# A change to a kernel

A Trainium2 kernel in raw Bass. Each change is traced through the code before it is run; then its result is given, and at the end why.

## The inputs

From the reference program:

~~~python
kernel_name = 'mk_xattn_ffn_d2_seqx_r4_fc6c06'
~~~

The reference program's inputs, by name, type and shape:

~~~text
x: float32 [128, 128, 256]
ctx_1024: float32 [128, 128, 256]
mask_1x1xSxS2_ik1: int32 [1, 1, 128, 128]
L0_xattn_w_q: float32 [256, 256]
L0_xattn_b_q: float32 [256]
L0_xattn_w_k: float32 [256, 256]
L0_xattn_b_k: float32 [256]
L0_xattn_w_v: float32 [256, 256]
L0_xattn_b_v: float32 [256]
L0_xattn_w_o: float32 [256, 256]
L0_xattn_b_o: float32 [256]
L0_ffn_Wg: float32 [256, 8]
L0_ffn_bg: float32 [8]
L0_ffn_W1: float32 [8, 256, 1024]
L0_ffn_b1: float32 [8, 1024]
L0_ffn_W2: float32 [8, 1024, 256]
L0_ffn_b2: float32 [8, 256]
L1_xattn_Wv: float32 [16, 16]
L1_xattn_Wk: float32 [16, 16]
L1_xattn_Wq: float32 [16, 16]
L1_xattn_Wo: float32 [256, 256]
L1_xattn_bo: float32 [256]
L1_ffn_W_fc: float32 [1024, 256]
L1_ffn_W_proj: float32 [256, 1024]
~~~

## The kernel

This version passes the check below. Parts that the changes do not touch are left out, as marked.

~~~python
from contextlib import ExitStack
import concourse.bass as bass
from concourse import mybir
F32 = mybir.dt.float32
F16 = mybir.dt.float16
BF16 = mybir.dt.bfloat16
I32 = mybir.dt.int32
U32 = mybir.dt.uint32
ALU = mybir.AluOpType
ACT = mybir.ActivationFunctionType
AX = mybir.AxisListType
P = 128
S = 128
D = 256
KB = D // P
HEADS = 16
DK = D // HEADS
PAIR = 2
QB = HEADS // 2
EXP = 8
HID = 1024
HB = HID // P
EPS = 1e-5
LN_X, CTX_X, W_X, QK_X, Y_X, H_X = 10, 6, 8, 6, 6, 6
# ... lines 25 to 40 stand in the diff
    def __init__(self, sem, per=1, count=None):
        self.sem, self.per, self.count = sem, per, count
    def wait(self, eng, unit, k=None):
        k = self.per if k is None else k
        v = unit.no * self.per + k
        if unit.static:
            if self.count is not None:
                v = min(v, self.count * self.per)
            if v <= 0:
                return
        eng.wait_ge(self.sem, v)
class DmaSig:
    def __init__(self, sems, n=1):
        self.sems, self.n = sems, n
    def inc(self, dma, unit):
        dma.then_inc(self.sems[unit.slot], 16)
    def wait(self, eng, unit):
        if unit.static and unit.no < 0:
            return
        eng.wait_ge(self.sems[unit.slot], (unit.turn + 1) * (16 * self.n))
# ... lines 61 to 80 stand in the diff
        for lag, task in tasks:
            if s - lag < count:
                task(Unit(0, s - lag))
# ... lines 84 to 103 stand in the diff
    def sb(self, name, shape, dt):
        return self.ctx.enter_context(self.nc.sbuf_tensor(f"{self.stage}_{name}", shape, dt))
    def ps(self, name):
        return self.ctx.enter_context(self.nc.psum_tensor(f"{self.stage}_{name}", [P, 512], F32))
    def sem(self, name):
        self.whole.sems.append(self.nc.alloc_semaphore(name=f"{self.stage}_{name}"))
        return self.whole.sems[-1]
# ... lines 111 to 113 left out
    def sig(self, name, per=1, count=None):
        return Sig(self.sem(name), per, count)
    def dsig(self, name, n=1):
        return DmaSig([self.sem(f"{name}_a"), self.sem(f"{name}_b")], n)
def three_passes(eng, out, l_hi, l_lo, r_hi, r_lo, start, stop):
    eng.matmul(out, l_hi, r_hi, start=start, stop=False)
    eng.matmul(out, l_hi, r_lo, start=False, stop=False)
    return eng.matmul(out, l_lo, r_hi, start=False, stop=stop)
def constants(nc, k, io):
    c = {}
    c["ident"] = k.sb("ident", [P, P], F32)
    c["identb"] = k.sb("identb", [P, P], BF16)
    c["sel"] = k.sb("sel", [P, HEADS, P], BF16)
    c["ones10"] = k.sb("ones10", [2, D], F16)
    c["ones6"] = k.sb("ones6", [2, D], F16)
    c["minus_half"] = k.sb("minus_half", [P, PAIR], F32)
    s = k.sem("s_const")
    with nc.Block() as block:
        @block.gpsimd
        def _(g):
# ... lines 134 to 141 left out
            for m in ("ident", "identb"):
                g.affine_select(out=c[m][:, :], in_=c[m][:, :], compare_op=ALU.not_equal, fill=1.0,
                                base=0, pattern=[[-1, P]], channel_multiplier=1).then_inc(s, 1)
# ... lines 145 to 153 left out
def prepare_weights(nc, k, c, mats, rows):
    out = {}
    jobs = []
    for name, w, tr in mats:
        n_out, n_in = (w.shape[0], w.shape[1]) if tr else (w.shape[1], w.shape[0])
        hi = k.sb(f"{name}_hi", [P, n_in // P, n_out], F16)
        lo = k.sb(f"{name}_lo", [P, n_in // P, n_out], F16)
# ... lines 161 to 163 left out
    with ExitStack() as tmp:
        kk = Kit(nc, tmp, f"{k.stage}_tmp", k.whole)
        bank = [kk.ps(f"prep_ps{i}") for i in range(2)]
# ... lines 167 to 191 left out
        with nc.Block() as block:
# ... lines 193 to 217 left out
            def _(act):
                act.wait_ge(s_ld, 16 * len(loads))
                for n, (kind, raw, ib, ob, nb, hi, lo, _l) in enumerate(ordered):
# ... lines 221 to 223 left out
                    else:
                        src = raw[:, ib, :]
                    act.activation(hi, src, ACT.Copy, scale=p2(W_X)).then_inc(s_hi, 1)
                for name, b in rows:
                    raw, parts, dst = rrow[name]
                    act.activation(parts[:, 0, :], raw[:, :], ACT.Copy, scale=p2(W_X)).then_inc(s_hi, 1)
            @block.vector
            def _(v):
                v.wait_ge(s_ld, 16 * len(loads))
                for n, (kind, raw, ib, ob, nb, hi, lo, _l) in enumerate(ordered):
                    v.wait_ge(s_hi, n + 1)
                    src = bank[n % 2][:, 0:nb * P] if kind == "t" else raw[:, ib, :]
                    v.scalar_tensor_tensor(out=lo, in0=src, scalar=p2(W_X), in1=hi, op0=ALU.mult,
                                           op1=ALU.subtract).then_inc(s_lo, 1)
                for n, (name, b) in enumerate(rows):
                    raw, parts, dst = rrow[name]
# ... lines 240 to 244 left out
class Norm:
# ... lines 246 to 251 left out
        self.xn = [k.sb(f"{name}_xn{i}", [P, PAIR, D], F32) for i in range(2)]
        self.s_st = k.sig(f"{name}_s_st", PAIR)
        self.s_mv = k.sig(f"{name}_s_mv", PAIR)
        self.s_ve = k.sig(f"{name}_s_ve")
# ... lines 256 to 266 left out
    def rstd(self, g, u):
        s = u.slot
        self.s_mv.wait(g, u)
        self.s_xn.wait(g, u.back(2))
        settle(g, self.ticks_g)
        g.tensor_scalar(self.ve[s][:, :], self.mv[s][:, :, 1], EPS, p2(-2 * LN_X), ALU.add,
                        ALU.mult).then_inc(self.s_ve.sem, 1)
        self.s_ve.wait(g, u)
        g.tensor_tensor(self.rs[s][:, :], self.ve[s][:, :], self.c["minus_half"][:, :],
                        ALU.pow).then_inc(self.s_rs.sem, 1)
    def apply(self, v, u, x):
        s = u.slot
        self.s_rs.wait(v, u)
        for a in range(PAIR):
            v.tensor_scalar(self.xn[s][:, a, :], x[:, a, :], self.mv[s][:, a, 0:1],
                            self.rs[s][:, a:a + 1], ALU.subtract, ALU.mult).then_inc(self.s_xn.sem, 1)
def transpose_pair(pe, bank, x, ident):
    for kb in range(KB):
        for a in range(PAIR):
# ... lines 286 to 291 stand in the diff
    units = n_seq // PAIR
    exp_scale = p2(-2 * QK_X) * (DK ** -0.5 if first else D ** -0.5)
    x_in, x_out, h_out = (io["x"], io["x1"], io["h"]) if first else (io["x2"], io["x3"], io["h3"])
    ctx = ExitStack()
# ... lines 296 to 310 stand in the diff
        mT = two("mT", [P, PAIR, S], BF16)
        pt = [k.sb(f"pt{i}", [P, CH, S], F32) for i in range(4)]
        yE = two("yE", [P, PAIR, 512], F32)
        rec = two("rec", [P, PAIR, HEADS], F32)
        yn = two("yn", [P, PAIR, D], F32)
        yT = two("yT", [P, 2, KB, PAIR * S], F16)
        x1 = two("x1", [P, PAIR, D], F32)
        hT = two("hT", [P, 2, KB, PAIR * S], F16)
# ... lines 319 to 321 left out
        qkd = [nc.dram_tensor(f"qk_scratch{int(first)}{i}", (4, D, PAIR * S), F16, kind="Internal").ap() for i in range(2)]
        ring = [k.ps(f"ring{i}") for i in range(3)]
        sb_ = [k.ps(f"score{i}") for i in range(2)]
# ... lines 325 to 353 stand in the diff
        with nc.Block() as block:
            @block.sync
            def _(sp):
                def load(u):
                    s = u.slot
                    ln0.s_xn.wait(sp, u.back(2))
                    d_x.inc(sp.dma_start(xin[s][:, :, :], xv[u.no]), u)
                    (s_tc if first else s_ve).wait(sp, u.back(2))
                    d_c.inc(sp.dma_start(cin[s][:, :, :], cv[u.no]), u)
                def store_x1(u):
                    s_x1.wait(sp, u)
                    d_x1.inc(sp.dma_start(x1v[u.no], x1[u.slot][:, :, :]), u)
                def store_h(u):
                    s_hl.wait(sp, u)
                    s_hh.wait(sp, u)
                    d_h.inc(sp.dma_start(h_out[u.no], hT[u.slot][:, :, :, :]), u)
                def reload_x(u):
                    s_x1.wait(sp, u.back(2))
                    d_xr.inc(sp.dma_start(xr[u.slot][:, :, :], xv[u.no]), u)
                def store_ct(u):
                    s_cl.wait(sp, u)
# ... lines 375 to 400 stand in the diff
                    d_h.wait(sp, last)
                    if first:
                        d_ct.wait(sp, last)
                if first:
                    sp.wait_ge(s_idx, 1)
                    sp.dma_start(idx_d, i8[0:n_seq, 0:2]).then_inc(s_idxd, 16)
# ... lines 407 to 417 stand in the diff
                    s_mx.wait(p, u)
                    s_mt.wait(p, u.back(2))
                    settle(p, ticks_g)
                    part = [m3[s][:, :, 16 * i:16 * i + 16] for i in range(PARTS)]
# ... lines 422 to 429 left out
                    then(p.tensor_tensor(nm[s][:, :, :], nm[s][:, :, :], part[0], ALU.subtract))
                    then(p.tensor_copy(part[1], nm[s][:, :, :]))
                    then(p.tensor_tensor(nm[s][:, :, :], nm[s][:, :, :], part[1], ALU.subtract))
                    then(p.tensor_copy(part[2], nm[s][:, :, :]))
# ... lines 434 to 461 stand in the diff
                            three_passes(pe, o, hi[:, kb, mb * P:(mb + 1) * P], lo[:, kb, mb * P:(mb + 1) * P],
                                         x[:, 0, kb, :], x[:, 1, kb, :], kb == 0, False)
                        m = pe.matmul(o, w[bias][:, mb * P:(mb + 1) * P], ones[:, :], start=False, stop=True)
# ... lines 465 to 471 stand in the diff
                        m = three_passes(pe, ring[2][:, kb * 256:(kb + 1) * 256], hi[:, 0, :], lo[:, 0, :],
                                         x[:, 0, kb, :], x[:, 1, kb, :], True, True)
# ... lines 474 to 480 stand in the diff
                        for kb in range(KB):
                            three_passes(pe, o, x[:, 0, kb, at], x[:, 1, kb, at], hi[:, kb, :], lo[:, kb, :],
                                         kb == 0, False)
                        m = pe.matmul(o, ones[:, 0:S], w[bias][:, :], start=False, stop=True)
# ... lines 485 to 500 stand in the diff
                    rows = slice(64 * hh, 64 * hh + 3 * DK)
# ... lines 502 to 513 stand in the diff
                                          skip_group_check=True)
                        m.then_inc(s_s.sem, 1)
# ... lines 516 to 523 stand in the diff
                def score_t(n):
                    a, ch = n // CHUNKS, n % CHUNKS
                    hh, g4 = ch // 2, ch % 2
                    rows = slice(64 * hh, 64 * hh + 3 * DK)
                    at = slice(a * S, (a + 1) * S)
                    def go(u):
                        s_e.wait(pe, u, n - 1)
                        s_mte.wait(pe, u)
# ... lines 532 to 538 stand in the diff
                                      skip_group_check=True)
                        for j in range(CH):
                            m = pe.matmul(o[:, j, :], c["sel"][rows, 8 * hh + 4 * g4 + j, :], mT[u.slot][rows, a, :],
                                          start=False, stop=j == CH - 1, skip_group_check=True)
                        m.then_inc(s_st.sem, 1)
                    return go
                def av(n):
                    a, ch = n // CHUNKS, n % CHUNKS
                    hh, g4 = ch // 2, ch % 2
                    def go(u):
                        s_e.wait(pe, u, n + 1)
                        if n == 0:
                            s_ve.wait(pe, u)
                        if ch == 0:
# ... lines 553 to 589 stand in the diff
                        at = slice(a * S, (a + 1) * S)
                        for kb in range(KB):
                            three_passes(pe, out, hT[u.slot][:, 0, kb, at], hT[u.slot][:, 1, kb, at], hi[:, kb, :],
# ... lines 593 to 640 stand in the diff
                        s_st.wait(act, u, n + 1)
                        s_av.wait(act, u, n - 3)
                        act.activation(pt[n % 4][:, :, :], tb[n % 2][:, :].rearrange("p (j n) -> p j n", j=CH),
                                       ACT.Exp, scale=exp_scale).then_inc(s_e.sem, 1)
                    return go
                def copy_y(a):
                    def go(u):
                        s_av.wait(act, u, CHUNKS * (a + 1))
                        s_yt.wait(act, u.back(2), a + 1)
                        act.activation(yE[u.slot][:, a, :], avb[:, :], ACT.Copy).then_inc(s_ye.sem, 1)
                    return go
                def copy_gate(u):
                    s_g.wait(act, u)
# ... lines 654 to 686 stand in the diff
                def norm0(u):
                    s_tx.wait(v, u.back(2))
                    ln0.apply(v, u, xin[u.slot])
                def add_x(u):
                    s_o.wait(v, u)
# ... lines 692 to 698 stand in the diff
                    s_x1.wait(v, u)
                    ln1.stats(v, u, x1[u.slot])
                def norm1(u):
                    s_t1.wait(v, u.back(2))
                    ln1.apply(v, u, x1[u.slot])
                def row_max(n):
                    a, ch = n // CHUNKS, n % CHUNKS
                    def go(u):
                        s_s.wait(v, u, n + 1)
                        if n == 0:
                            s_m3.wait(v, u.back(2))
                        v.tensor_reduce(mx[u.slot][:, a, CH * ch:CH * ch + CH],
                                        sb_[n % 2][:, :].rearrange("p (j n) -> p j n", j=CH), AX.X,
                                        ALU.max).then_inc(s_mx.sem, 1)
                    return go
                def norm_y(a):
# ... lines 715 to 722 stand in the diff
                        v.tensor_tensor(yn[u.slot][:, a, :].rearrange("p (b hh d) -> p hh b d", hh=2, d=DK),
                                        y[:, :, 0:DK].rearrange("p (hh b) d -> p hh b d", hh=2),
                                        r.to_broadcast([P, 2, QB, DK]), ALU.mult).then_inc(s_yn.sem, 1)
                    return go
                def top(u):
                    s_gl.wait(v, u)
                    s_gt.wait(v, u.back(2))
                    settle(v, ticks_v)
                    for a in range(PAIR):
                        v.max(g8[u.slot][:, a, :], gl[u.slot][:, a, :]).then_inc(s_g8.sem, 1)
                    s_g8.wait(v, u)
# ... lines 734 to 744 stand in the diff
        e = kk.sb("gate_e", [P, n_seq], F32)
        d = kk.sb("gate_d", [P, n_seq], F32)
        s = kk.sem("s_gate")
        with nc.Block() as block:
            @block.vector
            def _(v):
                v.tensor_tensor(d[:, :], top[:, :, 1], top[:, :, 0], ALU.subtract).then_inc(s, 1)
# ... lines 752 to 756 left out
                v.tensor_scalar(gate[:, :, 0], d[:, :], p2(-H_X - W_X), None, ALU.mult).then_inc(s, 1)
                v.wait_ge(s, 5)
                v.tensor_tensor(gate[:, :, 1], gate[:, :, 0], e[:, :], ALU.mult).then_inc(s, 1)
            @block.scalar
            def _(act):
                act.wait_ge(s, 1)
                act.activation(e[:, :], d[:, :], ACT.Exp).then_inc(s, 1)
def prepare_experts(nc, k, c, io, idx_d, n_seq):
# ... lines 765 to 772 left out
    with ExitStack() as tmp:
        kk = Kit(nc, tmp, f"{k.stage}_expert", k.whole)
        raw = [kk.sb(f"expert_raw{i}", [P, KB * HID], F32) for i in range(3)]
        b1r = kk.sb("b1_raw", [EXP * HB, P], F32)
        bank = kk.ps("b1_ps")
        s_ld = [kk.sem(f"expert_ld{i}") for i in range(3)]
        s_hi, s_lo, s_b, s_t, s_i = (kk.sem(f"expert_{x}") for x in ("hi", "lo", "b", "t", "i"))
        def view(i, name):
            return raw[i % 3][:, :].rearrange("p (b n) -> p b n", b=KB if name == "w1" else HB)
        with nc.Block() as block:
            @block.sync
            def _(sp):
# ... lines 785 to 792 left out
            def _(pe):
# ... lines 794 to 796 left out
            def _(act):
# ... lines 798 to 801 left out
            def _(v):
# ... lines 803 to 810 left out
def experts(nc, k0, c, w, io, n_seq, gate):
    units = n_seq // PAIR
    NC = PAIR * 2 * 2
    with ExitStack() as ctx:
        k = Kit(nc, ctx, f"{k0.stage}_loop", k0.whole)
        two = lambda name, shape, dt: [k.sb(f"{name}{i}", shape, dt) for i in range(2)]
        hT = two("moe_h", [P, 2, KB, PAIR * S], F16)
# ... lines 818 to 820 left out
        NH = 4
        hf = [k.sb(f"hf{i}", [P, 4, S], F32) for i in range(NH)]
        hh = [k.sb(f"hh{i}", [P, 4, S], F16) for i in range(NH)]
# ... lines 824 to 826 left out
        d_h, d_x, d_o = k.dsig("m_h"), k.dsig("m_x"), k.dsig("m_o")
# ... lines 828 to 957 left out
        kk = Kit(nc, tmp, f"{k.stage}_shared", k.whole)
        bd = [kk.sb(f"bd{i}", [P, P], F32) for i in range(3)]
        wo = kk.sb("wo_raw2", [P, KB, D], F32)
# ... lines 961 to 964 left out
        s_z, s_ld, s_mk, s_pe, s_v, s_a = (kk.sem(f"sh_{x}") for x in ("z", "ld", "mk", "pe", "v", "a"))
# ... lines 966 to 1013 left out
                v.scalar_tensor_tensor(out=w["wo"][1][:, :, :], in0=v4(b3[:, :]), scalar=p2(W_X),
                                       in1=w["wo"][0][:, :, :], op0=ALU.mult, op1=ALU.subtract)
# ... lines 1016 to 1018 left out
F_X = 4
def spiking(nc, k0, c, w, io, n_seq):
    units = n_seq // PAIR
    NC = HB // 2
# ... lines 1023 to 1025 left out
        two = lambda name, shape, dt: [k.sb(f"{name}{i}", shape, dt) for i in range(2)]
        hT = two("sp_h", [P, 2, KB, PAIR * S], F16)
# ... lines 1028 to 1037 left out
        d_h, d_x, d_o = k.dsig("p_h"), k.dsig("p_x"), k.dsig("p_o")
        s_m1, s_r, s_q, s_hi, s_lo, s_m2 = (k.sig(f"p_{n}", NC) for n in "m1 r q hi lo m2".split())
# ... lines 1040 to 1108 left out
                def copy_y(u):
                    s_m2.wait(act, u)
                    s_out.wait(act, u.back(2))
                    act.activation(y[u.slot][:, :, :], yb[u.slot][:, :].rearrange("p (a n) -> p a n", a=PAIR), ACT.Copy,
                                   scale=p2(-F_X - W_X)).then_inc(s_y.sem, 1)
# ... lines 1114 to 1165 left out
def build(nc, io, n_seq=128):
    with ExitStack() as ctx:
        k = Kit(nc, ctx, "all")
        c = constants(nc, k, io)
        for name in ("x1", "x2", "x3"):
            io[name] = nc.dram_tensor(f"{name}_scratch", (n_seq, S, D), F32, kind="Internal").ap()
        for name in ("h", "h3"):
            io[name] = nc.dram_tensor(f"{name}_scratch", (n_seq // PAIR, P, 2, KB, PAIR * S), F16, kind="Internal").ap()
        io["ct"] = nc.dram_tensor("ct_scratch", (n_seq // PAIR, 2, D, PAIR * S), F16, kind="Internal").ap()
        idx_d = nc.dram_tensor("idx_scratch", (n_seq, 2), U32, kind="Internal").ap()
        top = k.sb("top", [P, n_seq, 2], F32)
        gate = k.sb("gate", [P, n_seq, 2], F32)
# ... lines 1178 to 1204 left out
def kernel(**inputs):
# ... lines 1206 to 1209 left out
    arrays, io = {}, {}
    short = {"ctx_1024": "ctx", "mask_1x1xSxS2_ik1": "mask"}
    for name, value in inputs.items():
# ... lines 1213 to 1217 left out
        io[key] = nc.dram_tensor(f"in_{key}", a.shape, mybir.dt.from_np(a.dtype), kind="ExternalInput").ap()
    n_seq = io["x"].shape[0]
    io["out"] = nc.dram_tensor("out_x", tuple(io["x"].shape), F32, kind="ExternalOutput").ap()
# ... lines 1221 to 1223 left out
~~~

## The check

Each version is built for the chip and then run in the instruction-level simulator with its race detector on. The run must end, and the outputs must be finite and agree with the reference within bounds. A version can fail by a data race, a semaphore race, a deadlock, NaN or inf, wrong values, a read of memory that it has not written, or a refusal by the build. The simulator fills memory that was never written with NaN and refuses most reads of bytes that still belong to an earlier tile.

## Change 1, to the kernel above

~~~diff
--- before.py
+++ after.py
@@ -25,16 +25,16 @@
 PARTS = 3
 CHUNKS = 4
 CH = 4
+LOOP = 4
 def p2(e):
     return float(2.0 ** e)
 class Unit:
     def __init__(self, base, off):
         self.base, self.off = base, off
-        self.slot = off % 2
-        static = isinstance(base, int)
-        self.no = 2 * base + off if static else base * 2 + off
-        self.turn = base + off // 2
-        self.static = static
+        self.slot, self.slot4 = off % 2, off % 4
+        self.static = isinstance(base, int)
+        self.no = base * LOOP + off
+        self.turn = base * (LOOP // 2) + off // 2
     def back(self, lag):
         return Unit(self.base, self.off - lag)
 class Sig:
@@ -61,20 +61,20 @@
 def settle(eng, ticks):
     eng.sem_inc(ticks, 1)
 def run_steps(eng, tasks, count, depth):
-    peel = depth + 2 + depth % 2
+    peel = -(-(depth + 2) // LOOP) * LOOP
     if count <= peel:
         for s in range(count + depth):
             for lag, task in tasks:
                 if 0 <= s - lag < count:
                     task(Unit(0, s - lag))
         return
-    assert count % 2 == 0
+    assert count % LOOP == 0
     for s in range(peel):
         for lag, task in tasks:
             if s - lag >= 0:
                 task(Unit(0, s - lag))
-    with eng.Fori(peel // 2, count // 2) as i:
-        for k in range(2):
+    with eng.Fori(peel // LOOP, count // LOOP) as i:
+        for k in range(LOOP):
             for lag, task in tasks:
                 task(Unit(i, k - lag))
     for s in range(count, count + depth):
@@ -84,20 +84,17 @@
 class Bank:
     def __init__(self, users, count):
         self.users, self.count = users, count
-    def wait(self, eng, n, unit):
-        step_off = unit.off + self.users[n][0]
-        for d in range(1, 1 + 8 * len(self.users)):
-            m = n - d
-            lag, freed, k = self.users[m % len(self.users)]
-            if lag == 9999:
-                continue
-            before = Unit(unit.base, step_off + m // len(self.users) - lag)
+        self.at = {u[0]: i for i, u in enumerate(users)}
+    def wait(self, eng, name, unit):
+        n = self.at[name]
+        step = unit.off + self.users[n][1]
+        for m in range(n - 1, n - 1 - 8 * len(self.users), -1):
+            _, lag, freed, k = self.users[m % len(self.users)]
+            before = Unit(unit.base, step + m // len(self.users) - lag)
             if unit.static and not 0 <= before.off < self.count:
                 continue
             freed.wait(eng, before, k)
             return
-def split_dma(eng, dst, src):
-    return eng.dma_start(dst, src)
 class Kit:
     def __init__(self, nc, ctx, stage, whole=None):
         self.nc, self.ctx, self.stage, self.whole, self.sems = nc, ctx, stage, whole or self, []
@@ -286,6 +283,11 @@
             at = (kb * PAIR + a) * P
             m = pe.transpose(bank[:, at:at + P], x[:, a, kb * P:(kb + 1) * P], ident)
     return m
+T_FIRST = 5
+def lag_t(n):
+    return 4 if n < T_FIRST else 5
+def slot_of(buffers, u):
+    return buffers[u.slot if len(buffers) == 2 else u.slot4]
 def v4(t):
     return t.rearrange("p (b n) -> p b n", b=KB)
 def attention(nc, k0, c, w, io, n_seq, first, glog_top=None, idx_d=None):
@@ -296,15 +298,16 @@
     with ctx:
         k = Kit(nc, ctx, f"{k0.stage}_loop", k0.whole)
         two = lambda name, shape, dt: [k.sb(f"{name}{i}", shape, dt) for i in range(2)]
+        four = lambda name, shape, dt: [k.sb(f"{name}{i}", shape, dt) for i in range(4)]
         xin = two("xin", [P, PAIR, D], F32)
         cin = two("cin", [P, PAIR, D], F32)
         xr = two("xr", [P, PAIR, D], F32)
         xT = two("xT", [P, 2, KB, PAIR * S], F16)
-        cT = two("cT", [P, 2, KB, PAIR * S], F16)
+        cT = four("cT", [P, 2, KB, PAIR * S], F16)
         qk = two("qk", [P, 4, KB, PAIR * S], F16)
-        qS = two("qS", [P, QB, PAIR * S], F16)
-        kS = two("kS", [P, QB, PAIR * S], F16)
-        vx = two("vx", [P, PAIR, HEADS, 2 * DK], F32)
+        qS = four("qS", [P, QB, PAIR * S], F16)
+        kS = four("kS", [P, QB, PAIR * S], F16)
+        vx = four("vx", [P, PAIR, HEADS, 2 * DK], F32)
         mx = two("mx", [P, PAIR, HEADS], F32)
         nm = two("nm", [P, PAIR, HEADS], F32)
         m3 = two("m3", [P, PAIR, P], BF16)
@@ -325,29 +328,29 @@
         tb = [k.ps(f"scoreT{i}") for i in range(2)]
         avb = k.ps("av")
         tag = "a" if first else "b"
-        s_init, N0 = k.sem("s_init"), 8
+        s_init, N0 = k.sem("s_init"), 14
         ticks_v, ticks_g = k.sem("ticks_v"), k.sem("ticks_g")
         ln0, ln1 = (Norm(k, f"{n}{tag}", c, ticks_v, ticks_g) for n in ("ln0", "ln1"))
         d_x, d_c, d_xr = k.dsig("d_x"), k.dsig("d_c"), k.dsig("d_xr")
-        d_qk, d_st, d_x1, d_h = k.dsig("d_qk"), k.dsig("d_st", 12), k.dsig("d_x1"), k.dsig("d_h")
+        d_q, d_k, d_x1, d_h = k.dsig("d_q"), k.dsig("d_k"), k.dsig("d_x1"), k.dsig("d_h")
+        d_stq, d_stk = k.dsig("d_stq", 6), k.dsig("d_stk", 6)
         d_ct = k.dsig("d_ct")
         g = lambda name, per=1: k.sig(name, per)
         s_tx, s_tc, s_xh, s_xl, s_ch, s_cl = g("s_tx"), g("s_tc"), g("s_xh"), g("s_xl"), g("s_ch"), g("s_cl")
         s_q, s_k, s_v, s_qh, s_ql, s_kh, s_kl, s_ve = (g(n) for n in "s_q s_k s_v s_qh s_ql s_kh s_kl s_vev".split())
         NC = PAIR * CHUNKS
+        DEPTH = 7
         s_s, s_mx, s_st, s_e, s_av = (g(n, NC) for n in "s_s s_mx s_st s_e s_av".split())
         s_ye, s_yt, s_rec, s_yn = (g(n, PAIR) for n in "s_ye s_yt s_rec s_yn".split())
         s_m3, s_mt, s_mte = g("s_m3", 7), g("s_mt"), g("s_mte")
         s_y2, s_yh, s_yl, s_o, s_x1, s_t1, s_hh, s_hl = (g(n) for n in "s_y2 s_yh s_yl s_o s_x1 s_t1 s_hh s_hl".split())
         s_g, s_gl, s_g8, s_gt = g("s_g"), g("s_gl"), g("s_g8", PAIR), g("s_gt")
         s_idx, s_idxd = k.sem("s_idx"), k.sem("s_idxd")
-        if first:
-            bank0 = Bank([(1, s_xl, 1), (4, s_mte, 1), (2, s_kl, 1), (4, s_yn, 2)], units)
-            bank1 = Bank([(1, s_cl, 1), (6, s_gl, 1), (2, s_ve, 1), (5, s_hl, 1)], units)
-        else:
-            bank0 = Bank([(1, s_xl, 1), (4, s_mte, 1), (9999, s_kl, 1), (4, s_yn, 2)], units)
-            bank1 = Bank([(9999, s_cl, 1), (9999, s_gl, 1), (9999, s_ve, 1), (5, s_hl, 1)], units)
-        bank2 = Bank([(5, s_x1, 1), (2, s_ql, 1), (4, s_yn, 1), (4, s_yl, 1)], units)
+        only_first = lambda *users: list(users) if first else []
+        banks = [Bank([("y0", 5, s_yn, 1)] + only_first(("k", 2, s_kl, 1)) + [("y1", 5, s_yn, 2), ("t_y", 5, s_yl, 1)], units),
+                 Bank([("o", 6, s_x1, 1), ("t_max", 4, s_mte, 1), ("t_x", 1, s_xl, 1), ("t_1", 6, s_hl, 1)]
+                      + only_first(("gate", 6, s_gl, 1)), units),
+                 Bank([("q", 2, s_ql, 1)] + only_first(("t_c", 1, s_cl, 1), ("v", 2, s_ve, 1)), units)]
         xv = x_in.rearrange("(u a) s d -> u s a d", a=PAIR)
         cv = io["ctx"].rearrange("(u a) s d -> u s a d", a=PAIR)
         x1v = x_out.rearrange("(u a) s d -> u s a d", a=PAIR)
@@ -375,26 +378,42 @@
                     s_ch.wait(sp, u)
                     d_ct.inc(sp.dma_start(io["ct"][u.no].rearrange("w (b p) n -> p w b n", p=P),
                                           cT[u.slot][:, :, :, :]), u)
-                def stacks(u):
-                    s = u.slot
+                def store_q(u):
                     s_ql.wait(sp, u)
+                    d_stq.wait(sp, u.back(2))
+                    d_q.inc(sp.dma_start(scratch(u, 0), qk[u.slot][:, 0:2, :, :]), u)
+                def store_k(u):
+                    s_kl.wait(sp, u)
+                    d_stk.wait(sp, u.back(2))
+                    d_k.inc(sp.dma_start(scratch(u, 2), qk[u.slot][:, 2:4, :, :]), u)
+                def scratch(u, at):
+                    return qkd[u.slot][at:at + 2].rearrange("w (b p) n -> p w b n", p=P)
+                def stack(u, done, dst, parts):
+                    for hh in range(2):
+                        for i, part in enumerate(parts):
+                            src = part.rearrange("(b h d) n -> h d b n", h=2, d=DK)[hh]
+                            at = 64 * hh + DK * i
+                            done.inc(sp.dma_start(dst[u.slot4][at:at + DK, :, :], src), u)
+                def stack_q(u):
+                    d_q.wait(sp, u)
+                    s_st.wait(sp, u.back(4))
+                    hi, lo = qkd[u.slot][0], qkd[u.slot][1]
+                    stack(u, d_stq, qS, (hi, hi, lo))
+                def stack_k(u):
                     if first:
-                        s_kl.wait(sp, u)
-                    d_st.wait(sp, u.back(2))
-                    n = 4 if first else 2
-                    d_qk.inc(sp.dma_start(qkd[s][0:n].rearrange("w (b p) n -> p w b n", p=P), qk[s][:, 0:n, :, :]), u)
-                    d_qk.wait(sp, u)
-                    s_st.wait(sp, u.back(2))
-                    s_s.wait(sp, u.back(2))
-                    for dst, order in ((qS, (0, 0, 1)), (kS, (2, 3, 2))):
-                        for hh in range(2):
-                            for part, which in enumerate(order):
-                                src = qkd[s][which] if first or which < 2 else io["ct"][u.no][which - 2]
-                                src = src.rearrange("(b h d) n -> h d b n", h=2, d=DK)[hh]
-                                at = 64 * hh + DK * part
-                                d_st.inc(sp.dma_start(dst[s][at:at + DK, :, :], src), u)
-                tasks = [(0, load), (5, store_x1), (6, store_h), (4, reload_x)] + [(2, store_ct)] * first
-                run_steps(sp, tasks + [(2, stacks)], units, 6)
+                        d_k.wait(sp, u)
+                        hi, lo = qkd[u.slot][2], qkd[u.slot][3]
+                    else:
+                        hi, lo = io["ct"][u.no][0], io["ct"][u.no][1]
+                    s_st.wait(sp, u.back(4))
+                    stack(u, d_stk, kS, (hi, lo, hi))
+                if first:
+                    tasks = [(2, store_ct), (0, load), (6, store_x1), (2, store_q), (5, reload_x), (2, store_k),
+                             (2, stack_q), (2, stack_k), (6, store_h)]
+                else:
+                    tasks = [(2, stack_k), (0, load), (6, store_x1), (2, store_q), (5, reload_x), (2, stack_q),
+                             (6, store_h)]
+                run_steps(sp, tasks, units, DEPTH)
                 for s in range(2):
                     last = Unit(0, units - 2 + s)
                     d_x1.wait(sp, last)
@@ -407,11 +426,12 @@
                     sp.wait_ge(s_idxd, 16)
             @block.gpsimd
             def _(p):
-                for s in range(2):
-                    p.memset(m3[s][:, :, :], 0.0).then_inc(s_init, 1)
-                    p.memset(vx[s][:, :, :, :], 1.0).then_inc(s_init, 1)
-                    p.memset(qS[s][:, :, :], 0.0).then_inc(s_init, 1)
-                    p.memset(kS[s][:, :, :], 0.0).then_inc(s_init, 1)
+                for t in m3:
+                    p.memset(t[:, :, :], 0.0).then_inc(s_init, 1)
+                for t in vx:
+                    p.memset(t[:, :, :, :], 1.0).then_inc(s_init, 1)
+                for t in qS + kS:
+                    p.memset(t[:, :, :], 0.0).then_inc(s_init, 1)
                 p.wait_ge(s_init, N0)
                 def maxima(u):
                     s = u.slot
@@ -434,28 +454,30 @@
                     p.tensor_copy(m3[s][:, :, 64:112], m3[s][:, :, 0:48]).then_inc(s_m3.sem, 1)
                 def ctx_as_v(u):
                     d_c.wait(p, u)
-                    s_av.wait(p, u.back(2))
+                    s_av.wait(p, u.back(4))
                     settle(p, ticks_g)
-                    p.tensor_copy(vx[u.slot][:, :, :, 0:DK],
+                    p.tensor_copy(vx[u.slot4][:, :, :, 0:DK],
                                   cin[u.slot][:, :, :].rearrange("p a (h d) -> p a h d", d=DK)).then_inc(s_ve.sem, 1)
-                tasks = [(5, lambda u: ln1.rstd(p, u)), (0, lambda u: ln0.rstd(p, u))]
-                tasks += [] if first else [(2, ctx_as_v)]
-                run_steps(p, tasks + [(3, maxima)], units, 6)
+                def rstd0(u):
+                    ln0.rstd(p, u)
+                def rstd1(u):
+                    ln1.rstd(p, u)
+                run_steps(p, [(4, maxima), (6, rstd1)] + ([] if first else [(2, ctx_as_v)]) + [(0, rstd0)], units, DEPTH)
             @block.tensor
             def _(pe):
                 pe.wait_ge(s_init, N0)
                 ident = c["ident"][:, :]
                 def t_x(u):
                     ln0.s_xn.wait(pe, u)
-                    bank0.wait(pe, 0, u)
-                    transpose_pair(pe, ring[0], ln0.xn[u.slot], ident).then_inc(s_tx.sem, 1)
+                    banks[1].wait(pe, "t_x", u)
+                    transpose_pair(pe, ring[1], ln0.xn[u.slot], ident).then_inc(s_tx.sem, 1)
                 def t_c(u):
                     d_c.wait(pe, u)
-                    bank1.wait(pe, 0, u)
-                    transpose_pair(pe, ring[1], cin[u.slot], ident).then_inc(s_tc.sem, 1)
+                    banks[2].wait(pe, "t_c", u)
+                    transpose_pair(pe, ring[2], cin[u.slot], ident).then_inc(s_tc.sem, 1)
                 def project(u, bank, src, name, bias, ones):
                     hi, lo = w[name]
-                    x = src[u.slot]
+                    x = src(u)
                     for mb in range(KB):
                         o = bank[:, mb * 256:(mb + 1) * 256]
                         for kb in range(KB):
@@ -465,7 +487,7 @@
                     return m
                 def fold_q(u):
                     s_xl.wait(pe, u)
-                    bank2.wait(pe, 1, u)
+                    banks[2].wait(pe, "q", u)
                     hi, lo = w["wa"]
                     x = xT[u.slot]
                     for kb in range(KB):
@@ -474,7 +496,7 @@
                     m.then_inc(s_q.sem, 1)
                 def project_rows(u, bank, src, name, bias, ones):
                     hi, lo = w[name]
-                    x = src[u.slot]
+                    x = src(u)
                     for a in range(PAIR):
                         o = bank[:, a * D:(a + 1) * D]
                         at = slice(a * S, (a + 1) * S)
@@ -485,16 +507,16 @@
                     return m
                 def q(u):
                     s_xl.wait(pe, u)
-                    bank2.wait(pe, 1, u)
-                    project(u, ring[2], xT, "wq", "bq", c["ones10"]).then_inc(s_q.sem, 1)
+                    banks[2].wait(pe, "q", u)
+                    project(u, ring[2], lambda u: xT[u.slot], "wq", "bq", c["ones10"]).then_inc(s_q.sem, 1)
                 def kk(u):
                     s_cl.wait(pe, u)
-                    bank0.wait(pe, 2, u)
-                    project(u, ring[0], cT, "wk", "bk", c["ones6"]).then_inc(s_k.sem, 1)
+                    banks[0].wait(pe, "k", u)
+                    project(u, ring[0], lambda u: cT[u.slot4], "wk", "bk", c["ones6"]).then_inc(s_k.sem, 1)
                 def vv(u):
                     s_cl.wait(pe, u)
-                    bank1.wait(pe, 2, u)
-                    project_rows(u, ring[1], cT, "wv", "bv", c["ones6"]).then_inc(s_v.sem, 1)
+                    banks[2].wait(pe, "v", u)
+                    project_rows(u, ring[2], lambda u: cT[u.slot4], "wv", "bv", c["ones6"]).then_inc(s_v.sem, 1)
                 def score(n):
                     a, ch = n // CHUNKS, n % CHUNKS
                     hh, g4 = ch // 2, ch % 2
@@ -502,12 +524,13 @@
                     at = slice(a * S, (a + 1) * S)
                     def go(u):
                         if n == 0:
-                            d_st.wait(pe, u)
+                            d_stq.wait(pe, u)
+                            d_stk.wait(pe, u)
                         s_mx.wait(pe, u, n - 1)
                         for j in range(CH):
                             b = 4 * g4 + j
-                            m = pe.matmul(sb_[n % 2][:, j * S:(j + 1) * S], qS[u.slot][rows, b, at],
-                                          kS[u.slot][rows, b, at], start=first or j == 0, stop=first,
+                            m = pe.matmul(sb_[n % 2][:, j * S:(j + 1) * S], qS[u.slot4][rows, b, at],
+                                          kS[u.slot4][rows, b, at], start=first or j == 0, stop=first,
                                           skip_group_check=not first)
                         if not first:
                             m = pe.matmul(sb_[n % 2][:, :], c["identb"][:, :], w["mask"][:, :], start=False, stop=True,
@@ -516,8 +539,8 @@
                     return go
                 def t_max(u):
                     s_m3.wait(pe, u)
-                    bank0.wait(pe, 1, u)
-                    o = ring[0][:, 0:S].bitcast(BF16)
+                    banks[1].wait(pe, "t_max", u)
+                    o = ring[1][:, 0:S].bitcast(BF16)
                     for a in range(PAIR):
                         m = pe.transpose(o[:, a * S:(a + 1) * S], m3[u.slot][:, a, :], c["identb"][:, :])
                     m.then_inc(s_mt.sem, 1)
@@ -532,7 +555,7 @@
                         o = tb[n % 2][:, :].rearrange("p (j n) -> p j n", j=CH)
                         for j in range(CH):
                             b = 4 * g4 + j
-                            pe.matmul(o[:, j, :], kS[u.slot][rows, b, at], qS[u.slot][rows, b, at], start=j == 0,
+                            pe.matmul(o[:, j, :], kS[u.slot4][rows, b, at], qS[u.slot4][rows, b, at], start=j == 0,
                                       stop=False, skip_group_check=True)
                         if not first:
                             pe.matmul(tb[n % 2][:, :], c["identb"][:, :], w["maskT"][:, :], start=False, stop=False,
@@ -553,37 +576,34 @@
                             s_ye.wait(pe, u, a)
                         for j in range(CH):
                             head = 2 * (4 * g4 + j) + hh
-                            m = pe.matmul(avb[32 * j:32 * j + 32, ch * S:(ch + 1) * S], vx[u.slot][:, a, head, :],
+                            m = pe.matmul(avb[32 * j:32 * j + 32, ch * S:(ch + 1) * S], vx[u.slot4][:, a, head, :],
                                           pt[n % 4][:, j, :], start=True, stop=True)
                         m.then_inc(s_av.sem, 1)
                     return go
                 def y_rows(a):
                     def go(u):
                         s_ye.wait(pe, u, a + 1)
-                        if a == 0:
-                            bank2.wait(pe, 2, u)
-                        else:
-                            bank0.wait(pe, 3, u)
+                        banks[0].wait(pe, f"y{a}", u)
                         for ch in range(CHUNKS):
                             at = slice(ch * P, (ch + 1) * P)
-                            m = pe.transpose(ring[2 if a == 0 else 0][:, at], yE[u.slot][:, a, at], ident)
+                            m = pe.transpose(ring[0][:, at], yE[u.slot][:, a, at], ident)
                         m.then_inc(s_yt.sem, 1)
                     return go
                 def t_y(u):
                     s_yn.wait(pe, u)
-                    bank2.wait(pe, 3, u)
-                    transpose_pair(pe, ring[2], yn[u.slot], ident).then_inc(s_y2.sem, 1)
+                    banks[0].wait(pe, "t_y", u)
+                    transpose_pair(pe, ring[0], yn[u.slot], ident).then_inc(s_y2.sem, 1)
                 def o(u):
                     s_yl.wait(pe, u)
-                    bank2.wait(pe, 0, u)
-                    project_rows(u, ring[2], yT, "wo", "bo", c["ones6"]).then_inc(s_o.sem, 1)
+                    banks[1].wait(pe, "o", u)
+                    project_rows(u, ring[1], lambda u: yT[u.slot], "wo", "bo", c["ones6"]).then_inc(s_o.sem, 1)
                 def t_1(u):
                     ln1.s_xn.wait(pe, u)
-                    bank1.wait(pe, 3, u)
+                    banks[1].wait(pe, "t_1", u)
                     transpose_pair(pe, ring[1], ln1.xn[u.slot], ident).then_inc(s_t1.sem, 1)
                 def gate(u):
                     s_hl.wait(pe, u)
-                    bank1.wait(pe, 1, u)
+                    banks[1].wait(pe, "gate", u)
                     hi, lo = w["wg"]
                     for a in range(PAIR):
                         out = ring[1][:, a * EXP:(a + 1) * EXP]
@@ -593,48 +613,50 @@
                                          lo[:, kb, :], kb == 0, False)
                         m = pe.matmul(out, c["ones10"][:, 0:S], w["bg"][:, :], start=False, stop=True)
                     m.then_inc(s_g.sem, 1)
-                tasks = [(1, t_x)] + [(1, t_c)] * first + [(5, o), (4, t_max), (4, score_t(0))] + [(6, gate)] * first
-                for n in range(1, NC):
-                    tasks += [(4, score_t(n)), (4, av(n - 1))]
-                tasks += [(2, q if first else fold_q), (4, av(NC - 1)), (3, score(0)), (3, score(1))]
-                tasks += [(2, kk)] * first + [(3, score(2)), (3, score(3))] + [(2, vv)] * first
-                tasks += [(3, score(4)), (4, y_rows(0)), (3, score(5)), (4, y_rows(1)), (3, score(6)),
-                          (3, score(7)), (5, t_1), (4, t_y)]
-                run_steps(pe, tasks, units, 6)
+                items = [[(6, o)], [(5, y_rows(0)), (2, q if first else fold_q)], [(4, t_max)] + [(2, kk)] * first,
+                         [(1, t_x)] + [(1, t_c)] * first, [(5, y_rows(1)), (6, t_1)], [(2, vv)] * first,
+                         [(5, t_y)], [(6, gate)] * first]
+                tasks = []
+                for part in range(NC):
+                    n = (part + T_FIRST) % NC
+                    tasks += [(lag_t(n), score_t(n))] + items[part]
+                    n = (n - 1) % NC
+                    tasks += [(4 if n < T_FIRST - 1 else 5, av(n)), (3, score(part))]
+                run_steps(pe, tasks, units, DEPTH)
             @block.scalar
             def _(act):
                 act.wait_ge(s_init, N0)
                 def hi_part(done, src, dst, after, freed, scale):
                     def go(u):
                         after.wait(act, u)
-                        for f in freed:
-                            f.wait(act, u.back(2))
-                        act.activation(dst[u.slot][:, 0, :, :], v4(src), ACT.Copy, scale=scale).then_inc(done.sem, 1)
-                    return go
-                hi_x = hi_part(s_xh, ring[0][:, :], xT, s_tx, [s_q], 1.0)
-                hi_c = hi_part(s_ch, ring[1][:, :], cT, s_tc, [s_v, d_ct], p2(CTX_X))
-                hi_y = hi_part(s_yh, ring[2][:, :], yT, s_y2, [s_o], p2(Y_X))
-                hi_h = hi_part(s_hh, ring[1][:, :], hT, s_t1, [s_g] * first + [d_h], 1.0)
+                        for f, ago in freed:
+                            f.wait(act, u.back(ago))
+                        act.activation(slot_of(dst, u)[:, 0, :, :], v4(src), ACT.Copy, scale=scale).then_inc(done.sem, 1)
+                    return go
+                hi_x = hi_part(s_xh, ring[1][:, :], xT, s_tx, [(s_q, 2)], 1.0)
+                hi_c = hi_part(s_ch, ring[2][:, :], cT, s_tc, [(s_v, 4), (d_ct, 4)], p2(CTX_X))
+                hi_y = hi_part(s_yh, ring[0][:, :], yT, s_y2, [(s_o, 2)], p2(Y_X))
+                hi_h = hi_part(s_hh, ring[1][:, :], hT, s_t1, [(s_g, 2)] * first + [(d_h, 2)], 1.0)
                 def hi_q(u):
                     s_q.wait(act, u)
-                    d_qk.wait(act, u.back(2))
+                    d_q.wait(act, u.back(2))
                     act.activation(qk[u.slot][:, 0, :, :], v4(ring[2][:, :]), ACT.Copy,
                                    scale=p2(QK_X - LN_X - W_X)).then_inc(s_qh.sem, 1)
                 def hi_k(u):
                     s_k.wait(act, u)
-                    d_qk.wait(act, u.back(2))
+                    d_k.wait(act, u.back(2))
                     act.activation(qk[u.slot][:, 2, :, :], v4(ring[0][:, :]), ACT.Copy,
                                    scale=p2(QK_X - CTX_X - W_X)).then_inc(s_kh.sem, 1)
                 def copy_v(u):
                     s_v.wait(act, u)
-                    s_av.wait(act, u.back(2))
-                    act.activation(vx[u.slot][:, :, :, 0:DK],
-                                   ring[1][:, :].rearrange("p (a h d) -> p a h d", a=PAIR, d=DK), ACT.Copy,
+                    s_av.wait(act, u.back(4))
+                    act.activation(vx[u.slot4][:, :, :, 0:DK],
+                                   ring[2][:, :].rearrange("p (a h d) -> p a h d", a=PAIR, d=DK), ACT.Copy,
                                    scale=p2(-CTX_X - W_X)).then_inc(s_ve.sem, 1)
                 def copy_max(u):
                     s_mt.wait(act, u)
                     s_st.wait(act, u.back(2))
-                    act.activation(mT[u.slot][:, :, :], ring[0][:, 0:S].bitcast(BF16).rearrange("p (a n) -> p a n", a=PAIR),
+                    act.activation(mT[u.slot][:, :, :], ring[1][:, 0:S].bitcast(BF16).rearrange("p (a n) -> p a n", a=PAIR),
                                    ACT.Copy).then_inc(s_mte.sem, 1)
                 def expo(n):
                     def go(u):
@@ -654,33 +676,34 @@
                     s_g8.wait(act, u.back(2))
                     act.activation(gl[u.slot][:, :, :], ring[1][:, 0:PAIR * EXP].rearrange("p (a n) -> p a n", a=PAIR),
                                    ACT.Copy, scale=p2(-LN_X - W_X)).then_inc(s_gl.sem, 1)
-                tasks = [(1, hi_x)] + [(1, hi_c)] * first + [(4, copy_max)]
-                for n in range(NC):
-                    tasks.append((4, expo(n)))
-                    if n == 1 and first:
-                        tasks.append((6, copy_gate))
-                    if n == CHUNKS:
-                        tasks.append((4, copy_y(0)))
-                tasks += [(2, hi_q), (4, copy_y(1))] + [(2, hi_k), (2, copy_v)] * first + [(5, hi_h), (4, hi_y)]
-                run_steps(act, tasks, units, 6)
+                items = [[], [], [(2, hi_q), (4, copy_max)], [(2, hi_k)] * first, [(1, hi_x), (5, copy_y(1))],
+                         [(6, hi_h)], [(2, copy_v)] * first, [(5, hi_y)]]
+                tasks = []
+                for part in range(NC):
+                    n = (part + T_FIRST) % NC
+                    tasks += items[part] + [(lag_t(n), expo(n))]
+                    if part == 4:
+                        tasks += [(1, hi_c)] * first
+                tasks += [(4, copy_y(0))] + [(6, copy_gate)] * first
+                run_steps(act, tasks, units, DEPTH)
             @block.vector
             def _(v):
                 v.wait_ge(s_init, N0)
                 def lo_part(done, src, dst, w0, after, freed, scale):
                     def go(u):
                         after.wait(v, u)
-                        for f in freed:
-                            f.wait(v, u.back(2))
-                        v.scalar_tensor_tensor(out=dst[u.slot][:, w0 + 1, :, :], in0=v4(src), scalar=scale,
-                                               in1=dst[u.slot][:, w0, :, :], op0=ALU.mult,
+                        for f, ago in freed:
+                            f.wait(v, u.back(ago))
+                        v.scalar_tensor_tensor(out=slot_of(dst, u)[:, w0 + 1, :, :], in0=v4(src), scalar=scale,
+                                               in1=slot_of(dst, u)[:, w0, :, :], op0=ALU.mult,
                                                op1=ALU.subtract).then_inc(done.sem, 1)
                     return go
-                lo_x = lo_part(s_xl, ring[0][:, :], xT, 0, s_xh, [s_q], 1.0)
-                lo_c = lo_part(s_cl, ring[1][:, :], cT, 0, s_ch, [s_v, d_ct], p2(CTX_X))
-                lo_q = lo_part(s_ql, ring[2][:, :], qk, 0, s_qh, [d_qk], p2(QK_X - LN_X - W_X))
-                lo_k = lo_part(s_kl, ring[0][:, :], qk, 2, s_kh, [d_qk], p2(QK_X - CTX_X - W_X))
-                lo_y = lo_part(s_yl, ring[2][:, :], yT, 0, s_yh, [s_o], p2(Y_X))
-                lo_h = lo_part(s_hl, ring[1][:, :], hT, 0, s_hh, [s_g] * first + [d_h], 1.0)
+                lo_x = lo_part(s_xl, ring[1][:, :], xT, 0, s_xh, [(s_q, 2)], 1.0)
+                lo_c = lo_part(s_cl, ring[2][:, :], cT, 0, s_ch, [(s_v, 4), (d_ct, 4)], p2(CTX_X))
+                lo_q = lo_part(s_ql, ring[2][:, :], qk, 0, s_qh, [(d_q, 2)], p2(QK_X - LN_X - W_X))
+                lo_k = lo_part(s_kl, ring[0][:, :], qk, 2, s_kh, [(d_k, 2)], p2(QK_X - CTX_X - W_X))
+                lo_y = lo_part(s_yl, ring[0][:, :], yT, 0, s_yh, [(s_o, 2)], p2(Y_X))
+                lo_h = lo_part(s_hl, ring[1][:, :], hT, 0, s_hh, [(s_g, 2)] * first + [(d_h, 2)], 1.0)
                 def norm0_stats(u):
                     d_x.wait(v, u)
                     ln0.stats(v, u, xin[u.slot])
@@ -692,7 +715,7 @@
                     d_xr.wait(v, u)
                     d_x1.wait(v, u.back(2))
                     v.scalar_tensor_tensor(out=x1[u.slot][:, :, :],
-                                           in0=ring[2][:, :].rearrange("p (a n) -> p a n", a=PAIR),
+                                           in0=ring[1][:, :].rearrange("p (a n) -> p a n", a=PAIR),
                                            scalar=p2(-Y_X - W_X), in1=xr[u.slot][:, :, :], op0=ALU.mult,
                                            op1=ALU.add).then_inc(s_x1.sem, 1)
                 def norm1_stats(u):
@@ -715,8 +738,7 @@
                     def go(u):
                         s_yt.wait(v, u, a + 1)
                         s_y2.wait(v, u.back(2))
-                        bank = ring[2 if a == 0 else 0]
-                        y = bank[:, :].rearrange("p (h n) -> p h n", n=2 * DK)
+                        y = ring[0][:, :].rearrange("p (h n) -> p h n", n=2 * DK)
                         v.reciprocal(rec[u.slot][:, a, :], y[:, :, DK]).then_inc(s_rec.sem, 1)
                         s_rec.wait(v, u, a + 1)
                         r = rec[u.slot][:, a, :].rearrange("p (hh b) -> p hh b", hh=2).unsqueeze(3)
@@ -734,11 +756,14 @@
                     if u.static and u.no == 0:
                         v.max_index(i8[:, :], g8[0][:, 0, :], gl[0][:, 0, :]).then_inc(s_idx, 1)
                     v.tensor_copy(glog_top[:, bass.ts(u.no, PAIR), :], g8[u.slot][:, :, 0:2]).then_inc(s_gt.sem, 1)
-                tasks = [(1, lo_x)] + [(1, lo_c)] * first + [(5, add_x), (5, norm1_stats), (0, norm0_stats)]
-                tasks += [(6, top)] * first + [(5, norm1), (0, norm0), (2, lo_q), (3, row_max(0)), (3, row_max(1))]
-                tasks += [(2, lo_k)] * first + [(3, row_max(2)), (3, row_max(3)), (3, row_max(4)), (4, norm_y(0)), (3, row_max(5)),
-                         (4, norm_y(1)), (3, row_max(6)), (3, row_max(7)), (5, lo_h), (4, lo_y)]
-                run_steps(v, tasks, units, 6)
+                items = [([], [(6, add_x), (6, norm1_stats)]), ([], [(5, norm_y(0))]), ([], [(2, lo_q)]),
+                         ([(2, lo_k)] * first, [(6, norm1)]), ([(1, lo_x)], [(1, lo_c)] * first),
+                         ([(5, norm_y(1))], [(6, lo_h)]), ([], [(0, norm0_stats)]),
+                         ([(5, lo_y)], [(0, norm0)] + [(6, top)] * first)]
+                tasks = []
+                for part in range(NC):
+                    tasks += items[part][0] + [(3, row_max(part))] + items[part][1]
+                run_steps(v, tasks, units, DEPTH)
 def gates(nc, k, top, gate, n_seq):
     with ExitStack() as tmp:
         kk = Kit(nc, tmp, f"{k.stage}_tmp", k.whole)
~~~

### Trace

1. The diff, hunk by hunk.
- `LOOP = 4`; `Unit` gains `slot4 = off % 4`, `no = base * 4 + off`, `turn = base * 2 + off // 2`.
- `run_steps`: peel rounded to a multiple of 4, loop body of 4 steps.
- `Bank`: users looked up by name; `split_dma` removed.
- New `T_FIRST = 5`, `lag_t`, `slot_of`.
- `cT`, `qS`, `kS`, `vx` go from two buffers to four.
- `N0` 8 to 14; `d_qk`, `d_st` become `d_q`, `d_k`, `d_stq`, `d_stk` (6 DMAs each); `DEPTH = 7`; new bank tables for `ring[0..2]`.
- Context line `cT[u.slot][:, :, :, :]` in `store_ct` is unchanged; `stacks` splits into `store_q`, `store_k`, `stack_q`, `stack_k`; new sync task list.
- GpSimd: memsets over the longer lists; `ctx_as_v` uses `slot4`; new lags.
- PE: new ring banks, `slot4` reads of `cT`, `qS`, `kS`, `vx`; new task order.
- ACT and DVE: `hi_part`, `lo_part` use `slot_of` and per-signal lags; new ring banks and task orders.

2. Loop arithmetic. `n_seq=128` gives `units = 64`. `peel = ceil(9/4)*4 = 12`; `Fori(3, 16)` covers steps 12 to 63; the tail runs steps 64 to 70. At `i = 3, k = 0`, lag 2: `off = -2`, `no = 10`, `slot = 0`, `slot4 = 2`, `turn = 6 - 1 = 5`, matching 10 % 2, 10 % 4 and 10 // 2. The deepest look-back is lag 6 with `back(2)`: unit 12 - 8 = 4, not negative. At `i = 15, k = 3`, lag 0 gives unit 63. The lines where `experts` and `spiking` call `run_steps` are left out.

3. `N0`: 2 `m3` + 4 `vx` + 4 `qS` + 4 `kS` = 14 increments, equal to the constant. `stack` issues 2 × 3 = 6 DMAs per call, equal to `dsig("d_stq", 6)`; unit 0 waits for 96.

4. SBUF growth per partition: `cT` 2 × 2048 B, `qS` and `kS` 2 × 4096 B each, `vx` 2 × 4096 B, 28 KiB in all. The total cannot be formed because allocations are left out.

5. Which `cT` buffer is written, and which is stored? `hi_c` writes `slot_of(dst, u)[:, 0, :, :]` and `lo_c` writes `slot_of(dst, u)[:, w0 + 1, :, :]`. With `len(cT) == 4`, `slot_of` picks `slot4`. `kk` and `vv` read `cT[u.slot4]`. `store_ct` still reads `cT[u.slot]`.
- Unit 0: written `cT[0]`, stored `cT[0]`. Unit 1: `cT[1]` both ways.
- Unit 2: written `cT[2]`, stored `cT[0]`, which holds unit 0. Unit 3: written `cT[3]`, stored `cT[1]`.
- Unit 10: written `cT[2]`, stored `cT[0]` (unit 8). Unit 63: written `cT[3]`, stored `cT[1]` (unit 61).
So `io["ct"][u]` receives the context of unit u - 2 for half of the units. The bytes were written earlier, so the values are finite. `stack_k` with `first` false reads `io["ct"][u.no]` as the keys, so the second attention gets wrong keys for 32 of 64 units.

6. Is the read of `cT[0]` by `store_ct(2)` ordered before the next write, `hi_c(4)`? The direct wait is `(d_ct, 4)`: `d_ct.wait(act, Unit 0)`, semaphore `_a` at 16, which covers only `store_ct(0)`. The old code waited `back(2)`, which would have needed 32. An indirect chain must pass through an instruction that observes `d_ct_a` at 32.
- The waiters on `d_ct` are `hi_c`, `lo_c` and the final `d_ct.wait(sp, last)`. The value 32 on `_a` is first asked for by `hi_c(6)`, at step 7, after `hi_c(4)` at step 5.
- `store_ct(2)` is issued first in sync step 4, followed by `load(4)`. `t_c(4)` waits on `d_c` for unit 4, and `hi_c(4)` waits on `s_tc`. That orders the issue of the store before the write, but not its completion.
- The Trainium skill, "DMA: Bandwidth & Descriptors", states that completion is not FIFO per issuing engine and that the completion semaphore is the ordering an author has. A later load's semaphore is therefore no proof about the store.
No line orders the DMA read of `cT[0]` against the ACT write by `hi_c(4)` or the DVE write by `lo_c(4)`. The same pair recurs for `cT[1]` (store 3, write 5) and every four units after.

7. Does a deadlock come before step 5 of the pipeline? One step of the first attention, by PE part, with s the step:
- Part 0: `score_t(5)` needs `expo(3)`, ACT part 6 of the step before. `o` needs `lo_y`, DVE part 7 before, and its bank predecessor `gate` of the step before, freed by `copy_gate`, last on ACT. `add_x(s-6)` needs `reload_x` from sync step s-1.
- Part 1: `y_rows(0)` needs `copy_y(0)` of unit s-5, issued at lag 4 one step earlier. `copy_y(0)` needed `av(3)` at lag 4, PE part 7. `av(4)` in part 0 waits `s_ye` at 1, the same copy. `q` waits on `copy_v` of the step before.
- Part 2: `t_max` waits `add_x` (DVE part 0) and `maxima`; `kk` waits `norm_y(0)` (DVE part 1).
- Part 3: `score_t(0)` waits `copy_max`, ACT part 2. `t_x` waits `s_mte`, `t_c` waits `lo_q`. `av(7)` waits `expo(7)`, ACT part 2.
- Part 4: `y_rows(1)` waits `copy_y(1)`, which needs `av(7)` from part 3, and `lo_k`. `t_1` waits `norm1` (DVE part 3) and `lo_x` (DVE part 4, after `hi_x`). `av(0)` waits `s_ye` of the previous unit, again `copy_y(1)`.
- Parts 5 to 7: `vv` waits `lo_c`, after `hi_c`; `t_y` waits `norm_y(1)`; `gate` waits `lo_h`. Each producer sits in an earlier part.
- GpSimd: `rstd1` needs DVE part 0 and feeds part 3; `rstd0` needs part 6 and feeds part 7.
- Sync: `stack_q` and `stack_k` of unit s-2 feed `score(0)` at step s+1; `store_h` needs DVE part 5.
Every wait points backwards, so the pipeline reaches `hi_c(4)`.

8. Ring banks, first attention. `ring[0]` order is y0, k, y1, t_y; `ring[1]` is o, t_max, t_x, t_1, gate; `ring[2]` is q, t_c, v. These match the PE order of step 7, and each freeing signal is the last reader (`lo_*` follows `hi_*`). For `"y0"` of unit u: `step = u + 5`, `m = -1`, `before = u + 5 - 1 - 5 = u - 1`, signal `s_yl`, the reader of the previous `t_y`.

9. Remaining two-slot semaphores. `store_q(u)` waits `d_stq` of `back(2)` before the slot is reused, and `stack_q(u)` follows it on the same queue, so two units never share a count in flight. In the second attention `stack_k` has no `d_stk.wait(sp, u.back(2))`, only `s_st` of `back(4)`. `stack_k(u)` at the start of step u+2 adds to the semaphore that `score(0)` of unit u-2 waited on at step u+1. Sync step u+1 ended with `store_h`, which needs `lo_h` in DVE part 5 of that step, after `row_max(0)`, after that `score(0)`. The chain holds once u - 5 ≥ 0; for unit 2, `stack_q(1)` in step 3 follows `fold_q(1)` in PE part 1, after `score(0)` of unit 0 in part 0.

10. Weighing. Two faults come from one line, `cT[u.slot]` in `store_ct`. The wrong keys of step 5 are certain but show only at the output comparison. The unordered pair of step 6 exists on every schedule and is met at pipeline step 5 of the first attention, long before the end. A refusal for space cannot be judged from the printed lines. The forecast is a data race on `cT[0]` between the `store_ct(2)` DMA and `hi_c(4)`, with wrong values as the second outcome.

Verdict before the run: it fails with a data race (chance of passing: 3 in 100).

### Result

The version failed with a data race.

~~~text
RaceCondition: Single-core race (core 0)
WRITE(phase3_loop_kS0) without proper synchronization with prior op WRITE(phase3_loop_kS0) which is Pool instruction #752, but this WRITE is only synchronized with Pool instructions through #741. The current op is SDMA packets on HWDGE queue of SP (qSPDynamicHW) engines 0,1,2,3,4,5,6,7,8,9,10,11,12,13,14,15 (#1547 on engine 0).
Prior Instruction I-28070 :  PL Memset out=[dt.float16@phase3_loop_kS0_set:[[2048, 128], [1, 2048]]] mode=Const constant=0  update:S[phase3_loop_s_init]++1
Current Instruction I-27421 :  SP DMACopy out=[dt.float16@phase3_loop_kS0_set:[[2048, 16], [256, 8], [1, 256]]] in=[dt.float16@ct_scratch_set:[[256, 16], [8192, 8], [1, 256]]] queue=qSPDynamicHW mode=Copy oob_is_err=True cce_op=AluOpType.bypass single_packet=False ant_dge_precooked=True  update:S[phase3_loop_d_stk_a]+=16
~~~

## Trying a fix

In the second attention, a `kS0` packet of SP's DMA (#1547 on engine 0) is unordered against the Pool memset #752. SP knows Pool through #741; the memsets in list order make `kS0` the eleventh, 741 + 11 = 752. Change 1 puts `(2, stack_k)` first. At step 2, `stack_k(0)` skips `d_k`, and `s_st.wait(sp, u.back(4))` returns for a negative unit. The old `stacks` first waited `s_ql`, behind the tensor engine's `s_init` wait; `stack_q` still follows `store_q`. SP must see all 14 memsets: one wait before its steps covers every `kS` and `qS` buffer. Separately, `store_ct` reads `cT[u.slot]` while `slot_of` writes by `slot4`, so it stores the wrong units, as trace step 5 shows; the store needs `slot4`.

~~~diff
--- before.py
+++ after.py
@@ -378,5 +378,5 @@
                     s_ch.wait(sp, u)
                     d_ct.inc(sp.dma_start(io["ct"][u.no].rearrange("w (b p) n -> p w b n", p=P),
-                                          cT[u.slot][:, :, :, :]), u)
+                                          cT[u.slot4][:, :, :, :]), u)
                 def store_q(u):
                     s_ql.wait(sp, u)
@@ -414,4 +414,5 @@
                     tasks = [(2, stack_k), (0, load), (6, store_x1), (2, store_q), (5, reload_x), (2, stack_q),
                              (6, store_h)]
+                sp.wait_ge(s_init, N0)
                 run_steps(sp, tasks, units, DEPTH)
                 for s in range(2):
~~~

The SP wait at 14 orders every `kS` DMA after the memsets, and those depend on no DMA of this block, so no cycle arises. `store_ct` now stores the buffer just written, and `hi_c` waits for that very store four units later. The `d_ct` counts are unchanged and the run already got past them. `store_q(u-1)` keeps `stack_k(u)` behind `score(0)` of unit u-2. The remaining risk is a later fault in the second attention or in left-out lines; a pass is likely. Chance of passing: 84 in 100.

The patched version passed the check.

The run confirms the wait on `s_init` and a full pass; no chip ran the patched version. The wait cures the race. "SP must see all 14 memsets" is too strong: `kS0` needs the first eleven, and later buffers follow `s_ql`. So the wait also holds back loads, and the first attention, which needed none. A wait in `stack_k` would be narrower. `store_ct` stored wrong units for half of them; that hunk was not tested alone.

## Why change 1 failed

The rule comes from the Trainium skill, "Trainium Architecture — The Big Picture": engines run in parallel and are ordered only by semaphores. What protected the stacks before was `s_ql.wait(sp, u)` at the head of `stacks`, raised by DVE after `v.wait_ge(s_init, N0)`; the split left it in `store_q`. A chip could be harmed: a late memset zeroes loaded keys; whether that timing occurs is not run.

The trace in hindsight. The outcome was reached by a wrong cause. Steps 6 and 10 blamed "a data race on `cT[0]`"; the run got through the first attention without that report. Step 6 is false in "A later load's semaphore is therefore no proof about the store". Within one ring, a later packet's write comes after an earlier packet's read. `store_ct(2)` and `load(4)` go out in that order on one queue, and both span 128 partitions, so by the rule of the page that step 6 cites each runs on all 16 engines. The full `d_c` count that `t_c(4)` waits for therefore orders the store's read before `hi_c(4)`, and before `lo_c(4)`, which follows it. So step 6 is also false in "An indirect chain must pass through an instruction that observes `d_ct_a` at 32" and in "No line orders the DMA read of `cT[0]`", and step 10 in "The unordered pair of step 6 exists on every schedule". The wrong keys of step 5 were not run alone; the patched version also mends that line. Step 9 came closest, noting the thin waits of `stack_k`, but tested only semaphore reuse, not the memsets counted in step 3. Step 2's "unit 12 - 8 = 4" stands: `hi_h` is a lag-6 case with `back(2)`, and `stack_k` reaches only 12 - 2 - 4 = 6. Step 10's space doubt is settled: the build accepted the kernel.

To carry over. When a task is split or moved earlier on a queue, list for its first units which waits are still live after the negative look-backs drop out, and check that one of them, or an earlier wait on the same queue, follows the initial memset of the buffer the task writes, in each branch of `first`.
